# Attention start-up on the sync and tensor queues: earlier stack loads split into query and key halves, and an earlier hand-over from the expert phase

A Trainium2 kernel in raw Bass, reviewed for correctness before it was run.

## The reference

~~~python
import numpy as np
import jax
import jax.numpy as jnp
def _softmax(x, axis=-1):
    return jax.nn.softmax(x, axis=axis)
def _gelu(x):
    return jax.nn.gelu(x, approximate=True)
def _silu(x):
    return jax.nn.silu(x)
def _sigmoid(x):
    return jax.nn.sigmoid(x)
def _layernorm(x, axis=-1, eps=1e-05):
    m = jnp.mean(x, axis=axis, keepdims=True)
    v = jnp.var(x, axis=axis, keepdims=True)
    return (x - m) / jnp.sqrt(v + eps)
def _scatter_add(tgt, idx, src, axis=0):
    return tgt.at[idx].add(src)
def _segment_sum(src, seg, n):
    return jax.ops.segment_sum(src, seg, n)
kernel_name = 'mk_recurrent_d1_jaxref_r4_e8a0e9'
def setup_inputs(seed: int=0):
    np.random.seed(seed)
    _w = jnp.asarray
    def _L0_attn_setup():
        import jax, jax.numpy as jnp
        import numpy as np
        N_HEAD = 16
        WINDOW = 128
        CAUSAL = False
        def _window_attention(x, w_in, b_in, w_out, b_out):
            B, T, D = x.shape
            H = N_HEAD
            hd = D // H
            scale = 1.0 / jnp.sqrt(jnp.float32(hd))
            qkv = jnp.einsum('btd,ed->bte', x, w_in) + b_in
            q, k, v = jnp.split(qkv, 3, axis=-1)
            q = q.reshape(B, T, H, hd).transpose(0, 2, 1, 3)
            k = k.reshape(B, T, H, hd).transpose(0, 2, 1, 3)
            v = v.reshape(B, T, H, hd).transpose(0, 2, 1, 3)
            scores = jnp.einsum('bhqd,bhkd->bhqk', q, k) * scale
            idx = jnp.arange(T)
            diff = idx[:, None] - idx[None, :]
            if CAUSAL:
                allowed = (diff >= 0) & (diff <= WINDOW)
            else:
                allowed = jnp.abs(diff) <= WINDOW
            NEG = jnp.float32(-1e+30)
            scores = jnp.where(allowed[None, None, :, :], scores, NEG)
            attn = jax.nn.softmax(scores, axis=-1)
            ctx = jnp.einsum('bhqk,bhkd->bhqd', attn, v)
            ctx = ctx.transpose(0, 2, 1, 3).reshape(B, T, D)
            out = jnp.einsum('btd,ed->bte', ctx, w_out) + b_out
            return x + out
        key = jax.random.key(seed)
        ks = jax.random.split(key, 5)
        B, T, D = (1, 1024, 256)
        x = jax.random.normal(ks[0], (B, T, D), dtype=jnp.float32)
        w_in = jax.random.normal(ks[1], (3 * D, D), dtype=jnp.float32) * 0.02
        b_in = jax.random.normal(ks[2], (3 * D,), dtype=jnp.float32) * 0.02
        w_out = jax.random.normal(ks[3], (D, D), dtype=jnp.float32) * 0.02
        b_out = jax.random.normal(ks[4], (D,), dtype=jnp.float32) * 0.02
        return {'x': x, 'w_in': w_in, 'b_in': b_in, 'w_out': w_out, 'b_out': b_out}
    _L0_attn_in = _L0_attn_setup()
    def _L0_ffn_setup():
        import jax, jax.numpy as jnp
        import numpy as np
        B, S, H, I, E = (2, 1024, 256, 128, 8)
        key = jax.random.key(seed)
        ks = jax.random.split(key, 5)
        scale_h = 1.0 / np.sqrt(H)
        scale_i = 1.0 / np.sqrt(I)
        return {'hidden_states': jax.random.normal(ks[0], (B, S, H), dtype=jnp.float32), 'gate_w': jax.random.normal(ks[1], (E, H), dtype=jnp.float32) * scale_h, 'w_gate': jax.random.normal(ks[2], (E, I, H), dtype=jnp.float32) * scale_h, 'w_up': jax.random.normal(ks[3], (E, I, H), dtype=jnp.float32) * scale_h, 'w_down': jax.random.normal(ks[4], (E, H, I), dtype=jnp.float32) * scale_i}
    _L0_ffn_in = _L0_ffn_setup()
    _d = {'L0_attn_x': _L0_attn_in['x'], 'L0_attn_w_in': _L0_attn_in['w_in'], 'L0_attn_b_in': _L0_attn_in['b_in'], 'L0_attn_w_out': _L0_attn_in['w_out'], 'L0_attn_b_out': _L0_attn_in['b_out'], 'L0_ffn_gate_w': _L0_ffn_in['gate_w'], 'L0_ffn_w_gate': _L0_ffn_in['w_gate'], 'L0_ffn_w_up': _L0_ffn_in['w_up'], 'L0_ffn_w_down': _L0_ffn_in['w_down']}
    _x0 = _d['L0_attn_x']
    _d['L0_attn_x'] = jax.random.normal(jax.random.fold_in(jax.random.key(seed), 1), (16, 512, 256), dtype=_x0.dtype)
    del _x0
    return _d
def reference(L0_attn_x, L0_attn_w_in, L0_attn_b_in, L0_attn_w_out, L0_attn_b_out, L0_ffn_gate_w, L0_ffn_w_gate, L0_ffn_w_up, L0_ffn_w_down):
    def _L0_attn_ref(x, w_in, b_in, w_out, b_out):
        import jax, jax.numpy as jnp
        import numpy as np
        N_HEAD = 16
        WINDOW = 128
        CAUSAL = False
        def _window_attention(x, w_in, b_in, w_out, b_out):
            B, T, D = x.shape
            H = N_HEAD
            hd = D // H
            scale = 1.0 / jnp.sqrt(jnp.float32(hd))
            qkv = jnp.einsum('btd,ed->bte', x, w_in) + b_in
            q, k, v = jnp.split(qkv, 3, axis=-1)
            q = q.reshape(B, T, H, hd).transpose(0, 2, 1, 3)
            k = k.reshape(B, T, H, hd).transpose(0, 2, 1, 3)
            v = v.reshape(B, T, H, hd).transpose(0, 2, 1, 3)
            scores = jnp.einsum('bhqd,bhkd->bhqk', q, k) * scale
            idx = jnp.arange(T)
            diff = idx[:, None] - idx[None, :]
            if CAUSAL:
                allowed = (diff >= 0) & (diff <= WINDOW)
            else:
                allowed = jnp.abs(diff) <= WINDOW
            NEG = jnp.float32(-1e+30)
            scores = jnp.where(allowed[None, None, :, :], scores, NEG)
            attn = jax.nn.softmax(scores, axis=-1)
            ctx = jnp.einsum('bhqk,bhkd->bhqd', attn, v)
            ctx = ctx.transpose(0, 2, 1, 3).reshape(B, T, D)
            out = jnp.einsum('btd,ed->bte', ctx, w_out) + b_out
            return x + out
        return _window_attention(x, w_in, b_in, w_out, b_out)
    def _L0_ffn_ref(hidden_states, gate_w, w_gate, w_up, w_down):
        import jax, jax.numpy as jnp
        import numpy as np
        B, S, H, I, E = (2, 1024, 256, 128, 8)
        b, s, h = hidden_states.shape
        x = hidden_states.reshape(-1, h)
        logits = x @ gate_w.T
        top_v = jnp.max(logits, axis=-1)
        sel = jnp.argmax(logits, axis=-1)
        rw = jax.nn.sigmoid(top_v)
        out = jnp.zeros_like(x)
        n_exp = gate_w.shape[0]
        for e in range(n_exp):
            mask = (sel == e).astype(x.dtype)
            xs = x * (rw * mask)[:, None]
            g = xs @ w_gate[e].T
            u = xs @ w_up[e].T
            out = out + u * jax.nn.silu(g) @ w_down[e].T
        return out.reshape(b, s, h)
    x = L0_attn_x
    xn = _layernorm(x, axis=-1)
    s = _L0_attn_ref(xn, L0_attn_w_in, L0_attn_b_in, L0_attn_w_out, L0_attn_b_out)
    g = _silu(_L0_ffn_ref(xn, L0_ffn_gate_w, L0_ffn_w_gate, L0_ffn_w_up, L0_ffn_w_down))
    x = x + s * g
    return x
_drawn_inputs = setup_inputs
def setup_inputs(seed=0):
    import zlib
    import numpy as np
    out = dict(_drawn_inputs(seed))
    spreads = {}
    factors = {'L0_attn_w_in': 8.0, 'L0_attn_b_in': 8.0, 'L0_attn_w_out': 8.0, 'L0_attn_b_out': 8.0}
    for name, (base, spread) in spreads.items():
        noise = np.random.default_rng([zlib.crc32(name.encode()), seed]).standard_normal(out[name].shape)
        drawn = base * np.exp(spread * noise) if base else spread * noise
        out[name] = jnp.asarray(drawn.astype(out[name].dtype))
    for name, factor in factors.items():
        out[name] = (out[name] * factor).astype(out[name].dtype)
    return out
~~~

## The kernel before

This version passed the check below.

Parts that the change does not touch are left out, as marked.

~~~python
from contextlib import ExitStack
import concourse.bass as bass
from concourse import mybir
ALU = mybir.AluOpType
ACT = mybir.ActivationFunctionType
F32 = mybir.dt.float32
F32R = mybir.dt.float32r
BF16 = mybir.dt.bfloat16
I32 = mybir.dt.int32
U32 = mybir.dt.uint32
AX_X = mybir.AxisListType.X
P = 128
NEG = -1e30
EPS = 1e-5
PRODUCTS = ((0, 0), (0, 1), (1, 0))
def build(nc, x, w_qkv_t, b_in, w_out_t, b_out, gate_t, w_gate_t, w_up_t, w_down_t, out):
    SEQS, T, D = x.shape
    E, _, I = w_gate_t.shape
    HEADS = 16
    HD = D // HEADS
    N = SEQS * T
    TILES = N // P
    QT = T // P
    DC = D // P
    UNIT_HEADS = HEADS // 2
    PAIRS = UNIT_HEADS // 2
    SCALE = 1.0 / HD ** 0.5
    FT = TILES + E
    FG = FT // 4
    ROWS = FT * P
# ... lines 31 to 33 left out
    xn_dram = nc.dram_tensor("xn_scratch", [SEQS, P, QT, D], F32).ap()
    sorted_dram = nc.dram_tensor("sorted_scratch", [ROWS, D], F32).ap()
    y_dram = nc.dram_tensor("expert_out_scratch", [ROWS, D], F32).ap()
    parts_dram = nc.dram_tensor("parts_scratch", [2, 6, P, T], F32).ap()
    with ExitStack() as ctx:
        def sb(name, shape, dt=F32):
            return ctx.enter_context(nc.sbuf_tensor(name, shape, dt))
# ... lines 41 to 69 left out
        pad_position = sb("pad_position", [P, E], I32)
        experts_word = sb("experts_word", [P, FG], I32)
        pos4 = sb("pos4", [P, 2, 4], I32)
        x_in = sb("x_in", [P, 2, QT, D])
# ... lines 74 to 82 left out
        parts = sb("parts", [P, 4, T])
        q_stack = [sb(f"q_stack{c}", [P, UNIT_HEADS, T], F32R) for c in range(2)]
        k_stack = [w_gu[:, 0, c * PAIRS * T:(c + 1) * PAIRS * T].rearrange("p (a t) -> p a t", t=T) for c in range(2)]
        KEY_ROWS = slice(0, 6 * HD)
        MAX_ROWS = slice(6 * HD, 6 * HD + 2)
        v_stage = scores_and_values[:].rearrange("p a n -> p (a n)").rearrange("p (t h d) -> p t h d", t=QT, d=HD)
        x_next = sb("x_next", [P, QT, D])
        v_aug = [sb(f"v_aug{c}", [P, QT, UNIT_HEADS, 32]) for c in range(2)]
        neg_max = sb("neg_max", [P, 2, QT, 4])
        max_parts = sb("max_parts", [P, QT, 4, 2])
        max_t = sb("max_t", [8, T])
        probs = stage[:, 0:16 * 3 * P].rearrange("p (r h q) -> p r h q", r=4, h=4)
        raw = sb("raw", [P, 4, T])
        recip = sb("recip", [P, HEADS])
        ctx_n = sb("ctx_n", [P, QT, HEADS, HD])
        s_sum = sb("s_sum", [P, D])
        gated = x_in[:, 1]
# ... lines 100 to 108 left out
        ps = ctx.enter_context(nc.psum_tensor("ps", [P, 8, T], F32))
        names = """small_loaded weights_loaded weights_split consts_pool x_loaded0 x_loaded1 bn_done stats_done sd_done
            rstd_done xn_done xn_stored0 xn_stored1 rows_turned rows_hi rows_lo logits_done logits_copied logits_turned logits_kept routed route_link
            tanh_done onehot_ready counts_done positions_ready xn_again0 xn_again1 scaled padded pos_copied scattered0
            scattered1 experts_in0 experts_in1 experts_turned experts_hi experts_lo gu_done tanh_g_done act_g_done hid_done hid_turned
            hid_hi hid_lo y_done tanh_y_done y_ready y_stored0 y_stored1 next_loaded next_turned next_hi next_lo proj_done
            parts_hi parts_lo parts_written v_done v_staged v_copied stack_ready0 stack_ready1 s_done s_maxed max_hi
            max_lo max_turned max_evacuated m_ready0 m_ready1 st_done ex_done masked pv_done raw_done
            raw_turned recip_done ctx_done ctx_turned ctx_hi ctx_lo o_done sum_done gated_done residual_loaded
            residual_ready y_gathered out_ready out_stored ones_ready waits_passed""".split()
        sem = {name: ctx.enter_context(nc.semaphore(name)) for name in names}
        def carried(eng):
            eng.sem_inc(sem["waits_passed"], 1)
        def later(i, n):
            return not isinstance(i, int) or i >= n
        def product(dst, lhs, rhs, chunks, mm):
            todo = [(c, a, b) for c in range(chunks) for a, b in PRODUCTS]
            for n, (c, a, b) in enumerate(todo):
                last = mm(dst, lhs(a, c), rhs(b, c), start=(n == 0), stop=(n == len(todo) - 1))
            return last
        class Step:
            def __init__(self, i, c):
                inner = not isinstance(i, int)
                u = 2 * i + c
                self.u = u
# ... lines 134 to 141 left out
        OUTPUT_JOBS = [
# ... lines 143 to 159 left out
        def store_parts(eng, c):
            for n in range(3):
                eng.dma_start(parts_dram[c, 2 * n:2 * n + 2].rearrange("b r t -> r b t"), parts[:, n:n + 2]).then_inc(
                    sem["parts_written"], 16)
        block = ctx.enter_context(nc.Block())
        @block.sync
        def _(sp):
# ... lines 167 to 175 left out
            def load_rows(i, b, first=False):
                if not first:
                    sp.wait_ge(sem["xn_done"], i - 1)
                    carried(sp)
                sp.dma_start(x_in[:, b], x_g[i]).then_inc(sem[f"x_loaded{b}"], 16)
            def store_rows(i, b):
                sp.wait_ge(sem["xn_done"], i + 1)
                carried(sp)
                sp.dma_start(xn_dram[i], xn[:, b]).then_inc(sem[f"xn_stored{b}"], 16)
            load_rows(1, 1, first=True)
            with sp.Fori(0, SEQS // 2 - 1) as pair:
                store_rows(2 * pair, 0)
                load_rows(2 * pair + 2, 0)
                store_rows(2 * pair + 1, 1)
                load_rows(2 * pair + 3, 1)
            store_rows(SEQS - 2, 0)
            store_rows(SEQS - 1, 1)
            sp.wait_ge(sem["weights_split"], 3)
            gu = stage[:, 0:E * DC * 2 * I].rearrange("p (e c g i) -> p g c e i", e=E, c=DC, g=2)
            for g, w in enumerate((w_gate_t, w_up_t)):
                for c in range(DC):
                    sp.dma_start(gu[:, g, c], w[:, c * P:(c + 1) * P, :].rearrange("e p i -> p e i")).then_inc(
                        sem["weights_loaded"], 16)
            dn = stage[:, E * DC * 2 * I:].rearrange("p (e n) -> p e n", e=E)
            sp.dma_start(dn, w_down_t.rearrange("e i n -> i e n")).then_inc(sem["weights_loaded"], 16)
            sp.wait_ge(sem["xn_stored0"], 8 * SEQS)
            sp.wait_ge(sem["xn_stored1"], 8 * SEQS)
            sp.wait_ge(sem["rows_turned"], SEQS)
            sp.dma_start(xn[:, 0], xn_dram[0]).then_inc(sem["xn_again0"], 16)
            sp.dma_start(xn[:, 1], xn_dram[1]).then_inc(sem["xn_again1"], 16)
            sp.dma_start(x_next[:], xn_dram[0]).then_inc(sem["next_loaded"], 16)
            with sp.Fori(1, SEQS // 2) as pair:
                for b in range(2):
                    sp.wait_ge(sem["scaled"], 2 * pair + b - 1)
                    carried(sp)
                    sp.dma_start(xn[:, b], xn_dram[2 * pair + b]).then_inc(sem[f"xn_again{b}"], 16)
            sp.wait_ge(sem["scattered0"], 8 * TILES)
            sp.wait_ge(sem["scattered1"], 8 * TILES)
            sp.wait_ge(sem["padded"], 16 * E)
            xs_dram = sorted_dram.rearrange("(k t p) d -> k p t d", p=P, t=4)
            ys_dram = y_dram.rearrange("(k t p) d -> k p t d", p=P, t=4)
            def experts_load(k, b, first=False):
                if not first:
                    sp.wait_ge(sem["experts_turned"], k - 1)
                    carried(sp)
                sp.dma_start(xs[b], xs_dram[k]).then_inc(sem[f"experts_in{b}"], 16)
            def experts_store(k, b):
                sp.wait_ge(sem["y_ready"], k + 1)
                carried(sp)
                sp.dma_start(ys_dram[k], y_out[b]).then_inc(sem[f"y_stored{b}"], 16)
            experts_load(0, 0, first=True)
            experts_load(1, 1, first=True)
            for k in range(2, 5):
                experts_load(k, k % 2)
            with sp.Fori(0, FG // 2 - 3) as pair:
                for b in range(2):
                    experts_store(2 * pair + b, b)
                    experts_load(2 * pair + b + 5, 1 - b)
            experts_store(FG - 6, 0)
            experts_load(FG - 1, 1)
            for k in range(FG - 5, FG):
                experts_store(k, k % 2)
            def store_maxima(u, g, c):
                sp.wait_ge(sem["max_evacuated"], 2 * u + g + 1)
                carried(sp)
                for h in range(4):
                    stacked = PAIRS * (h % 2) + 2 * g + h // 2
                    sp.dma_start(q_stack[c][MAX_ROWS, stacked, :].bitcast(F32), max_t[2 * h:2 * h + 2, :]).then_inc(
                        sem[f"m_ready{g}"], 16)
            def load_stack(u, g, c):
                src = parts_dram[c].rearrange("b (j d p) t -> j b d (p t)", j=2, d=HD)[:, :, :, 2 * g * T:2 * (g + 1) * T]
                for j in range(2):
                    rows, h = slice(3 * HD * j, 3 * HD * (j + 1)), PAIRS * j + 2 * g
                    for n, dst in enumerate((q_stack[c][rows, h:h + 2, :], k_stack[c][rows, 2 * g:2 * g + 2, :])):
                        sp.dma_start(dst.rearrange("r p t -> r (p t)").bitcast(F32), src[j][3 * n:3 * n + 3]).then_inc(
                            sem[f"stack_ready{g}"], 16)
            sp.wait_ge(sem["parts_written"], 96)
            load_stack(0, 0, 0)
            load_stack(0, 1, 0)
            def step(i, c, has):
                u = has.u
                if has.load_next:
                    sp.wait_ge(sem["next_turned"], 2 * (i + 2))
                    carried(sp)
                    sp.dma_start(x_next[:], xn_dram[i + 2]).then_inc(sem["next_loaded"], 16)
                if isinstance(i, int) and i == -1 and c == 0:
                    for g in range(2):
                        sp.wait_ge(sem[f"stack_ready{g}"], 64)
                        load_stack(1, g, 1)
                if has.maxima_end:
                    store_maxima(u, 1, c)
                if has.project:
                    sp.wait_ge(sem["parts_lo"], 2 * (u + 2) + 2)
                    carried(sp)
                    store_parts(sp, c)
                    sp.wait_ge(sem["parts_written"], 48 * (u + 3))
                    carried(sp)
                    sp.wait_ge(sem["st_done"], 32 * u + 16)
                    carried(sp)
                    sp.wait_ge(sem["stack_ready0"], 64 * (u + 2))
                    carried(sp)
                    load_stack(u + 2, 0, c)
                if has.maxima:
                    store_maxima(u + 1, 0, 1 - c)
                if has.project:
                    sp.wait_ge(sem["st_done"], 32 * u + 32)
                    carried(sp)
                    sp.wait_ge(sem["stack_ready1"], 64 * (u + 2))
                    carried(sp)
                    load_stack(u + 2, 1, c)
                if c == 1 and has.output:
                    sp.wait_ge(sem["out_ready"], 4 * i)
                    carried(sp)
                    sp.dma_start(out_g[i - 1], gated).then_inc(sem["out_stored"], 16)
                if c == 1 and has.probs:
                    if isinstance(i, int) and i == 0:
                        sp.wait_ge(sem["y_stored0"], 8 * FG)
                        sp.wait_ge(sem["y_stored1"], 8 * FG)
                    sp.dma_start(xn[:, 0], xn_dram[i]).then_inc(sem["residual_loaded"], 16)
                    sp.dma_start(x_in[:, 0], x_g[i]).then_inc(sem["residual_loaded"], 16)
            attention(sp, step)
            sp.wait_ge(sem["out_stored"], 16 * SEQS)
        @block.gpsimd
        def _(pool):
            g = nc.gpsimd
            g.memset(ident[:], 0.0)
            g.memset(upper_b[:], 1.0)
            g.memset(mask[:], 0.0)
            g.memset(ones_b[:], 1.0)
            for c in range(2):
                g.memset(q_stack[c][:].bitcast(F32), 0.0)
            g.memset(eps_t[:], EPS).then_inc(sem["consts_pool"], 1)
            pool.wait_ge(sem["consts_pool"], 1)
            g.affine_select(out=ident[:], in_=ident[:], compare_op=ALU.not_equal, fill=1.0, base=0,
                            pattern=[[-1, P]], channel_multiplier=1)
            g.affine_select(out=upper_b[:], in_=upper_b[:], compare_op=ALU.is_gt, fill=0.0, base=0,
                            pattern=[[1, P]], channel_multiplier=-1)
            g.affine_select(out=mask[:, 0], in_=mask[:, 0], compare_op=ALU.is_ge, fill=NEG, base=0,
                            pattern=[[1, P]], channel_multiplier=-1)
            g.affine_select(out=mask[:, 2], in_=mask[:, 2], compare_op=ALU.is_ge, fill=NEG, base=0,
# ... lines 316 to 327 left out
            def scatter(i, b, first=False):
                if not first:
                    pool.wait_ge(sem[f"scattered{b}"], 32 * (i - b))
                    carried(pool)
                g.tensor_copy(pos4[:, b], position[:, bass.ds(i * 4, 4)]).then_inc(sem["pos_copied"], 1)
                pool.wait_ge(sem["pos_copied"], i + 1)
                carried(pool)
                pool.wait_ge(sem["scaled"], i + 1)
                carried(pool)
                for t in range(4):
                    g.indirect_dma_start(out=sorted_dram[:, :], out_offset=rows_at(pos4[:, b, t:t + 1]),
# ... lines 339 to 341 left out
            with pool.Fori(1, SEQS // 2) as pair:
                scatter(2 * pair, 0)
                scatter(2 * pair + 1, 1)
            pool.wait_ge(sem["gu_done"], FG)
            for c in range(2):
                last = g.memset(k_stack[c][P - 32:P].bitcast(F32), 1.0)
            last.then_inc(sem["ones_ready"], 1)
            pool.wait_ge(sem["ones_ready"], 1)
            pool.wait_ge(sem["small_loaded"], 96)
            pool.wait_ge(sem["y_stored0"], 8 * FG)
            pool.wait_ge(sem["y_stored1"], 8 * FG)
            def step(i, c, has):
                u = has.u
                for n in range(8):
                    if has.probs:
                        item = n % 4
                        lo, span = key_span(item)
                        pool.wait_ge(sem["ex_done"], 32 * u + 4 * n + 4)
                        carried(pool)
                        if item > 0:
                            v = probs[:, item, :, 0:P]
# ... lines 363 to 369 left out
                    if n == 1 and has.maxima:
                        if c == 1 or not later(i, 0):
                            pool.wait_ge(sem["v_staged"], 2 * (i + 2))
                            carried(pool)
                        if later(u if isinstance(i, int) else i, 1):
                            pool.wait_ge(sem["pv_done"], 8 * u)
                            carried(pool)
                        half = (1 - c) * UNIT_HEADS
                        g.tensor_copy(v_aug[1 - c][:, :, :, 0:HD],
                                      v_stage[:, :, half:half + UNIT_HEADS, :]).then_inc(sem["v_copied"], 1)
                    if c == 0 and n in (2, 3, 4, 5) and has.output:
                        if n == 2:
                            pool.wait_ge(sem["residual_loaded"], 32 * i)
                            carried(pool)
                        g.tensor_tensor(xn[:, 0, n - 2], xn[:, 0, n - 2], b_o[:], ALU.add).then_inc(
                            sem["residual_ready"], 1)
                    kind, t = OUTPUT_JOBS[c].get(n - 1, none) if n else ((OUTPUT_JOBS[0][7]) if c else none)
                    if kind == "out" and has.output:
                        pool.wait_ge(sem["gated_done"], 4 * (i - 1) + t + 1)
                        carried(pool)
                        g.tensor_tensor(gated[:, t], gated[:, t], x_in[:, 0, t], ALU.add).then_inc(sem["out_ready"], 1)
                    if c == 1 and n >= 6 and has.probs:
                        if n == 6:
                            if later(i, 1):
                                pool.wait_ge(sem["y_gathered"], 64 * i)
                                carried(pool)
                            g.tensor_copy(pos4[:, 0], position[:, bass.ds(i * 4, 4)]).then_inc(sem["pos_copied"], 1)
                            pool.wait_ge(sem["pos_copied"], SEQS + i + 1)
                            carried(pool)
                            if later(i, 1):
                                pool.wait_ge(sem["gated_done"], 4 * i)
                                carried(pool)
                        for t in (0, 1) if n == 6 else (2, 3):
                            g.indirect_dma_start(out=y_in[:, t, :], out_offset=None, in_=y_dram[:, :],
                                                 in_offset=rows_at(pos4[:, 0, t:t + 1])).then_inc(sem["y_gathered"], 16)
            attention(pool, step)
        @block.scalar
        def _(act):
# ... lines 408 to 446 left out
            def part_hi(w, c, n, first=False):
                act.wait_ge(sem["proj_done"], 2 * w + n + 1)
                if n == 0 and not first:
                    act.wait_ge(sem["parts_written"], 48 * w)
                col = 2 * n + c
                a.activation(parts[:, 1 + n].bitcast(F32R), ps[:, 7, :], ACT.Identity,
# ... lines 453 to 456 left out
            for w in range(2):
# ... lines 458 to 460 left out
                store_parts(act, w)
            act.wait_ge(sem["parts_written"], 96)
            def two_banks(b):
                return ps[:, b:b + 2, :].rearrange("p b (t n) -> p (b t) n", t=2)
            def experts_hi(k, b, first=False):
                act.wait_ge(sem["experts_turned"], k + 1)
                if not first:
                    act.wait_ge(sem["gu_done"], k - 1)
                a.activation(xt[b][:, 0], ps[:, 0:2, :], ACT.Copy).then_inc(sem["experts_hi"], 1)
            def gate_tanh(k, first=False):
                act.wait_ge(sem["gu_done"], k + 1)
                if not first:
                    act.wait_ge(sem["hid_done"], k)
                a.activation(tanh_g, two_banks(2)[:, :, 0:I], ACT.Tanh, scale=0.5).then_inc(sem["tanh_g_done"], 1)
            def hid_hi(k, first=False):
# ... lines 476 to 479 left out
            def result_tanh(k, first=False):
                act.wait_ge(sem["y_done"], k + 1)
                if not first:
                    act.wait_ge(sem["y_ready"], k)
                a.activation(tanh_y, two_banks(5), ACT.Tanh, scale=0.5).then_inc(sem["tanh_y_done"], 1)
            experts_hi(0, 0, first=True)
# ... lines 486 to 541 left out
        def _(dve):
# ... lines 543 to 550 left out
            for c in range(2):
                v.memset(v_aug[c][:], 1.0)
            def split(dst, src):
                link(v.tensor_copy(dst(0), src))
                return v.tensor_tensor(dst(1), src, dst(0).bitcast(F32), ALU.subtract)
# ... lines 556 to 727 left out
            def gate(k, first=False):
# ... lines 729 to 734 left out
                v.scalar_tensor_tensor(out=hid, in0=act_g, scalar=0.5, in1=two_banks(2)[:, :, I:2 * I], op0=ALU.mult,
                                       op1=ALU.mult).then_inc(sem["hid_done"], 1)
            def result(k, b, first=False):
                dve.wait_ge(sem["tanh_y_done"], k + 1)
                if not first:
                    dve.wait_ge(sem[f"y_stored{b}"], 8 * (k - b))
                v.scalar_tensor_tensor(out=y_out[b], in0=tanh_y, scalar=1.0, in1=two_banks(5), op0=ALU.add,
                                       op1=ALU.mult).then_inc(sem["y_ready"], 1)
            experts_lo(0, 0)
            experts_lo(1, 1)
# ... lines 745 to 765 left out
            def step(i, c, has):
# ... lines 767 to 776 left out
                def evacuate_maxima(w, g):
                    m = 2 * w + g
                    dve.wait_ge(sem["max_turned"], m + 1)
                    if not isinstance(m, int) or m > 0:
                        dve.wait_ge(sem[f"m_ready{1 - g}"], 64 * (w + g))
                    v.tensor_copy(max_t[:], ps[0:8, 7, :]).then_inc(sem["max_evacuated"], 1)
                def row_max(n):
                    head, tile = n // 4, n % 4
# ... lines 785 to 788 left out
                    v.tensor_tensor_reduce(out=ps[:, n % 3, 0:span * P], in0=ps[:, n % 3, 0:span * P],
                                           in1=mask[:, first:first + span].rearrange("p b k -> p (b k)"),
                                           scale=-1.0, scalar=-NEG, op0=ALU.add, op1=ALU.min,
                                           accum_out=neg_max[:, head // 4, tile, head % 4:head % 4 + 1]).then_inc(
                        sem["s_maxed"], 1)
                for n in range(8):
# ... lines 795 to 816 left out
                    kind, t = OUTPUT_JOBS[c].get(n, none)
                    done = 4 * (i - 1) + t if kind and has.output else 0
                    if kind == "turn" and has.output:
                        view = ps[:, 3, :].rearrange("p (h d) -> p h d", d=32)
                        dve.wait_ge(sem["raw_turned"], done + 1)
                        v.reciprocal(recip[:], view[:, :, HD]).then_inc(sem["recip_done"], 1)
                        dve.wait_ge(sem["recip_done"], done + 1)
                        if t == 0 and later(i, 2):
                            dve.wait_ge(sem["ctx_turned"], done)
                        v.tensor_tensor(ctx_n[:, t], view[:, :, 0:HD],
                                        recip[:].unsqueeze(2).to_broadcast([P, HEADS, HD]), ALU.mult).then_inc(
                            sem["ctx_done"], 1)
                    if kind == "back" and has.output:
# ... lines 830 to 845 left out
        def _(pe):
# ... lines 847 to 863 left out
            def logits_back(i, b, first=False):
                pe.wait_ge(sem["logits_copied"], i + 1)
                carried(pe)
                if not first:
                    pe.wait_ge(sem["logits_kept"], i - 1)
                    carried(pe)
                for t in range(QT):
                    last = tr(ps[:, 6 + b, t * E:(t + 1) * E], logits_t[0:E, b, t * P:(t + 1) * P], ident[0:E, 0:E])
# ... lines 872 to 941 left out
            def front_products(k, b, first=False):
                e = experts_of(k)
                pe.wait_ge(sem["experts_lo"], k + 1)
                if not first:
                    pe.wait_ge(sem["hid_done"], k)
                for t in range(4):
                    last = product(ps[:, 2 + t // 2, (t % 2) * 2 * I:(t % 2 + 1) * 2 * I],
                                   lambda a, c: xt[b][:, a, c, t * P:(t + 1) * P],
                                   lambda a, c: w_gu[:, a, bass.ds(e[t] * (DC * 2 * I) + c * 2 * I, 2 * I)], DC, mm)
                last.then_inc(sem["gu_done"], 1)
            def back_turn(k, first=False):
                pe.wait_ge(sem["hid_done"], k + 1)
                if not first:
                    pe.wait_ge(sem["hid_lo"], k)
# ... lines 956 to 958 left out
            def back_products(k, first=False):
                e = experts_of(k)
                pe.wait_ge(sem["hid_lo"], k + 1)
                if not first:
                    pe.wait_ge(sem["y_ready"], k)
                for t in range(4):
                    last = product(ps[:, 5 + t // 2, (t % 2) * D:(t % 2 + 1) * D],
                                   lambda a, c: hid_t[:, a, t * P:(t + 1) * P],
                                   lambda a, c: w_dn[:, a, bass.ds(e[t] * D, D)], 1, mm)
                last.then_inc(sem["y_done"], 1)
            front_turn(0, 0, first=True)
            front_turn(1, 1)
            front_products(0, 0, first=True)
            front_turn(2, 0)
            back_turn(0, first=True)
            front_products(1, 1)
            back_products(0, first=True)
            front_turn(3, 1)
            back_turn(1)
            with pe.Fori(1, FG // 2 - 1) as pair:
                for b in range(2):
                    k = 2 * pair + b
                    front_products(k, b)
                    back_products(k - 1)
                    front_turn(k + 2, b)
                    back_turn(k)
            for b, k in enumerate((FG - 2, FG - 1)):
                front_products(k, b)
                back_products(k - 1)
                back_turn(k)
            back_products(FG - 1)
            pe.wait_ge(sem["y_ready"], FG)
            def step(i, c, has):
                u = has.u
                def turn_maxima(w, g):
                    pe.wait_ge(sem["max_lo"], 2 * w + g + 1)
                    for t in range(QT):
                        last = tr(ps[0:8, 7, t * P:(t + 1) * P], max_parts[:, t].rearrange("p h l -> p (h l)"), ident[:])
                    last.then_inc(sem["max_turned"], 1)
                def spare_job(n):
                    if has.project and n == 0:
                        if c == 0:
                            pe.wait_ge(sem["next_lo"], 2 * (i + 2))
                        else:
                            pe.wait_ge(sem["v_staged"], 2 * (i + 2))
                        project(u + 2, c, 0)
                    if has.maxima_end and n == 1:
                        if has.project:
                            pe.wait_ge(sem["parts_lo"], 2 * (u + 2) + 1)
                        else:
                            pe.wait_ge(sem["max_evacuated"], 2 * u + 1)
                        turn_maxima(u, 1)
                    if has.project and n == 2:
                        if has.maxima_end:
                            pe.wait_ge(sem["max_evacuated"], 2 * u + 2)
                        else:
                            pe.wait_ge(sem["parts_lo"], 2 * (u + 2) + 1)
                        project(u + 2, c, 1)
                    if has.project and c == 0 and n == 3:
                        pe.wait_ge(sem["parts_lo"], 2 * (u + 2) + 2)
                        project_values(i + 1, 0)
                    if has.turn and n == 3:
                        pe.wait_ge(sem["parts_lo"], 2 * (u + 2) + 2)
                        turn_next(2 * (i + 2), 0)
                    if has.maxima and n == 4:
# ... lines 1024 to 1027 left out
                        elif has.project:
                            pe.wait_ge(sem["parts_lo"], 2 * (u + 2) + 2)
                        else:
                            pe.wait_ge(sem["max_evacuated"], 2 * u + 2)
                        turn_maxima(u + 1, 0)
                    if has.project and c == 0 and n == 5:
                        if has.maxima:
                            pe.wait_ge(sem["max_evacuated"], 2 * (u + 1) + 1)
                        else:
                            pe.wait_ge(sem["v_staged"], 2 * (i + 1) + 1)
                        project_values(i + 1, 1)
                    if has.turn and n == 5:
                        pe.wait_ge(sem["max_evacuated"], 2 * (u + 1) + 1)
                        turn_next(2 * (i + 2) + 1, 1)
                def output_job(n):
# ... lines 1043 to 1046 left out
                    if kind == "turn":
                        if t == 0:
                            pe.wait_ge(sem["raw_done"], 4 * i)
                            if later(i, 2):
                                pe.wait_ge(sem["sum_done"], done)
                        else:
                            pe.wait_ge(sem["ctx_done"], done)
                        for g in range(4):
                            last = tr(ps[:, 3, g * P:(g + 1) * P], raw[:, g, t * P:(t + 1) * P], ident[:])
                        last.then_inc(sem["raw_turned"], 1)
                    elif kind == "back":
                        if t == 0:
                            pe.wait_ge(sem["ctx_done"], 4 * i)
                        else:
                            pe.wait_ge(sem["sum_done"], done)
                        flat = ctx_n[:, t].rearrange("p h d -> p (h d)")
                        for ch in range(DC):
                            last = tr(ps[:, 3, ch * P:(ch + 1) * P], flat[:, ch * P:(ch + 1) * P], ident[:])
                        last.then_inc(sem["ctx_turned"], 1)
                    else:
                        pe.wait_ge(sem["ctx_lo"], done + 1)
                        product(ps[:, 3, 0:D], lambda a, ch: ctx_t[:, a, ch, :], lambda a, ch: w_o[:, a, ch, :], DC,
                                mm).then_inc(sem["o_done"], 1)
                def scores_t(n, h):
                    g, item = n // 4, n % 4
                    lo, span = key_span(item)
                    pair, j = 2 * g + h // 2, h % 2
                    e = 4 * n + h
                    if item == 0 and h == 0:
                        pe.wait_ge(sem[f"m_ready{g}"], 64 * (u + 1))
                    if not isinstance(i, int) or 32 * u + e >= 2:
                        pe.wait_ge(sem["ex_done"], 32 * u + e - 1)
                    mm(ps[:, 4 + e % 2, 0:span * P], k_stack[c][0:MAX_ROWS.stop, pair, item * P:(item + 1) * P],
                       q_stack[c][0:MAX_ROWS.stop, PAIRS * j + pair, lo * P:(lo + span) * P], start=True,
                       stop=True).then_inc(sem["st_done"], 1)
                def scores(n):
                    head, tile = n // 4, n % 4
                    pair, j = head // 2, head % 2
                    lo, span = key_span(tile)
                    if n % 16 == 0:
                        pe.wait_ge(sem[f"stack_ready{head // 4}"], 64 * (u + 2))
                    if not isinstance(i, int) or 32 * (u + 1) + n >= 3:
                        pe.wait_ge(sem["s_maxed"], 32 * (u + 1) + (n - 2 if n >= 2 else n - 1))
                    mm(ps[:, n % 3, 0:span * P], q_stack[1 - c][KEY_ROWS, PAIRS * j + pair, tile * P:(tile + 1) * P],
                       k_stack[1 - c][KEY_ROWS, pair, lo * P:(lo + span) * P], start=True, stop=True).then_inc(
                        sem["s_done"], 1)
                def context(w, half, n):
                    g, item = n // 4, n % 4
                    lo, span = key_span(item)
                    pe.wait_ge(sem["masked"], 8 * w + n + 1)
                    if item == 0:
                        if not isinstance(i, int) or 2 * w + g > 0:
                            pe.wait_ge(sem["raw_done"], 2 * w + g)
                        if g == 0:
                            pe.wait_ge(sem["v_copied"], w + 1)
                    for h in range(4):
                        last = mm(ps[32 * h:32 * h + 32, 6, lo * P:(lo + span) * P], v_aug[half][:, item, 4 * g + h, :],
                                  probs[:, item, h, 0:span * P], start=(item == 0), stop=(item == QT - 1),
                                  tile_position=(0, 32 * h), skip_group_check=True)
                    last.then_inc(sem["pv_done"], 1)
                def score_items(n, h):
                    if has.probs:
                        scores_t(n, h)
                    if has.maxima:
                        scores(4 * n + h)
                for n in range(8):
                    score_items(n, 0)
                    score_items(n, 1)
                    spare_job(n)
                    score_items(n, 2)
                    score_items(n, 3)
                    if n == 0 and has.probs_end:
                        context(u - 1, 1 - c, 7)
                    elif n > 0 and has.probs:
                        context(u, c, n - 1)
                    output_job(n)
            pe.wait_ge(sem["ones_ready"], 1)
            attention(pe, step)
def kernel(**inputs):
    import numpy as np
    import concourse.bacc as bacc
    from concourse.bass_utils import run_bass_kernel_spmd
    get = {k: np.asarray(v) for k, v in inputs.items()}
    def by_unit(a):
        qk, v = a[:512], a[512:]
        qk = qk.reshape((2, 2, 4, 2, 16) + a.shape[1:])
        qk = np.moveaxis(qk, 2, 4).reshape((512,) + a.shape[1:])
        return np.concatenate([qk, v])
    arrays = {
        "x": get["L0_attn_x"],
        "w_qkv_t": by_unit(get["L0_attn_w_in"]).T,
        "b_in": by_unit(get["L0_attn_b_in"]),
        "w_out_t": get["L0_attn_w_out"].T,
        "b_out": get["L0_attn_b_out"],
        "gate_t": get["L0_ffn_gate_w"].T,
        "w_gate_t": get["L0_ffn_w_gate"].transpose(0, 2, 1),
# ... lines 1143 to 1147 left out
    args = [nc.dram_tensor(k, list(a.shape), mybir.dt.from_np(a.dtype), kind="ExternalInput").ap()
            for k, a in arrays.items()]
    shape = list(arrays["x"].shape)
    args.append(nc.dram_tensor("out", shape, F32, kind="ExternalOutput").ap())
# ... lines 1152 to 1155 left out
~~~

## The change

The change shortens the gap between the expert phase and the first attention unit. Query stacks have their own memory, so all four query loads are issued as soon as the parts are in DRAM. Key stacks alias `w_gu`, so the first unit's keys are fetched once the last expert front product is done, ahead of the last two expert stores. The tensor engine starts the first scores after `hid_done` and waits for `y_ready` only before unit 0's probabilities, which need the remaining PSUM banks.

~~~diff
--- before.py
+++ after.py
@@ -208,8 +208,26 @@
                 for b in range(2):
                     sp.wait_ge(sem["scaled"], 2 * pair + b - 1)
                     carried(sp)
                     sp.dma_start(xn[:, b], xn_dram[2 * pair + b]).then_inc(sem[f"xn_again{b}"], 16)
+            def store_maxima(u, g, c):
+                sp.wait_ge(sem["max_evacuated"], 2 * u + g + 1)
+                carried(sp)
+                for h in range(4):
+                    stacked = PAIRS * (h % 2) + 2 * g + h // 2
+                    sp.dma_start(q_stack[c][MAX_ROWS, stacked, :].bitcast(F32), max_t[2 * h:2 * h + 2, :]).then_inc(
+                        sem[f"m_ready{g}"], 16)
+            def load_stack(g, c, n):
+                src = parts_dram[c].rearrange("b (j d p) t -> j b d (p t)", j=2, d=HD)[:, :, :, 2 * g * T:2 * (g + 1) * T]
+                for j in range(2):
+                    rows, h = slice(3 * HD * j, 3 * HD * (j + 1)), PAIRS * j + 2 * g
+                    dst = k_stack[c][rows, 2 * g:2 * g + 2, :] if n else q_stack[c][rows, h:h + 2, :]
+                    sp.dma_start(dst.rearrange("r p t -> r (p t)").bitcast(F32), src[j][3 * n:3 * n + 3]).then_inc(
+                        sem[f"stack_ready{g}"], 16)
+            sp.wait_ge(sem["parts_written"], 96)
+            for c in range(2):
+                for g in range(2):
+                    load_stack(g, c, 0)
             sp.wait_ge(sem["scattered0"], 8 * TILES)
             sp.wait_ge(sem["scattered1"], 8 * TILES)
             sp.wait_ge(sem["padded"], 16 * E)
             xs_dram = sorted_dram.rearrange("(k t p) d -> k p t d", p=P, t=4)
@@ -232,37 +250,24 @@
                     experts_store(2 * pair + b, b)
                     experts_load(2 * pair + b + 5, 1 - b)
             experts_store(FG - 6, 0)
             experts_load(FG - 1, 1)
-            for k in range(FG - 5, FG):
+            for k in range(FG - 5, FG - 2):
                 experts_store(k, k % 2)
-            def store_maxima(u, g, c):
-                sp.wait_ge(sem["max_evacuated"], 2 * u + g + 1)
-                carried(sp)
-                for h in range(4):
-                    stacked = PAIRS * (h % 2) + 2 * g + h // 2
-                    sp.dma_start(q_stack[c][MAX_ROWS, stacked, :].bitcast(F32), max_t[2 * h:2 * h + 2, :]).then_inc(
-                        sem[f"m_ready{g}"], 16)
-            def load_stack(u, g, c):
-                src = parts_dram[c].rearrange("b (j d p) t -> j b d (p t)", j=2, d=HD)[:, :, :, 2 * g * T:2 * (g + 1) * T]
-                for j in range(2):
-                    rows, h = slice(3 * HD * j, 3 * HD * (j + 1)), PAIRS * j + 2 * g
-                    for n, dst in enumerate((q_stack[c][rows, h:h + 2, :], k_stack[c][rows, 2 * g:2 * g + 2, :])):
-                        sp.dma_start(dst.rearrange("r p t -> r (p t)").bitcast(F32), src[j][3 * n:3 * n + 3]).then_inc(
-                            sem[f"stack_ready{g}"], 16)
-            sp.wait_ge(sem["parts_written"], 96)
-            load_stack(0, 0, 0)
-            load_stack(0, 1, 0)
+            sp.wait_ge(sem["gu_done"], FG)
+            load_stack(0, 0, 1)
+            load_stack(1, 0, 1)
+            experts_store(FG - 2, 0)
+            experts_store(FG - 1, 1)
             def step(i, c, has):
                 u = has.u
                 if has.load_next:
                     sp.wait_ge(sem["next_turned"], 2 * (i + 2))
                     carried(sp)
                     sp.dma_start(x_next[:], xn_dram[i + 2]).then_inc(sem["next_loaded"], 16)
                 if isinstance(i, int) and i == -1 and c == 0:
                     for g in range(2):
-                        sp.wait_ge(sem[f"stack_ready{g}"], 64)
-                        load_stack(1, g, 1)
+                        load_stack(g, 1, 1)
                 if has.maxima_end:
                     store_maxima(u, 1, c)
                 if has.project:
                     sp.wait_ge(sem["parts_lo"], 2 * (u + 2) + 2)
@@ -273,17 +278,19 @@
                     sp.wait_ge(sem["st_done"], 32 * u + 16)
                     carried(sp)
                     sp.wait_ge(sem["stack_ready0"], 64 * (u + 2))
                     carried(sp)
-                    load_stack(u + 2, 0, c)
+                    load_stack(0, c, 0)
+                    load_stack(0, c, 1)
                 if has.maxima:
                     store_maxima(u + 1, 0, 1 - c)
                 if has.project:
                     sp.wait_ge(sem["st_done"], 32 * u + 32)
                     carried(sp)
                     sp.wait_ge(sem["stack_ready1"], 64 * (u + 2))
                     carried(sp)
-                    load_stack(u + 2, 1, c)
+                    load_stack(1, c, 0)
+                    load_stack(1, c, 1)
                 if c == 1 and has.output:
                     sp.wait_ge(sem["out_ready"], 4 * i)
                     carried(sp)
                     sp.dma_start(out_g[i - 1], gated).then_inc(sem["out_stored"], 16)
@@ -986,9 +993,9 @@
                 front_products(k, b)
                 back_products(k - 1)
                 back_turn(k)
             back_products(FG - 1)
-            pe.wait_ge(sem["y_ready"], FG)
+            pe.wait_ge(sem["hid_done"], FG)
             def step(i, c, has):
                 u = has.u
                 def turn_maxima(w, g):
                     pe.wait_ge(sem["max_lo"], 2 * w + g + 1)
@@ -1083,9 +1090,10 @@
                     head, tile = n // 4, n % 4
                     pair, j = head // 2, head % 2
                     lo, span = key_span(tile)
                     if n % 16 == 0:
-                        pe.wait_ge(sem[f"stack_ready{head // 4}"], 64 * (u + 2))
+                        first_unit = isinstance(u, int) and u == -1
+                        pe.wait_ge(sem[f"stack_ready{head // 4}"], 96 if first_unit else 64 * (u + 2))
                     if not isinstance(i, int) or 32 * (u + 1) + n >= 3:
                         pe.wait_ge(sem["s_maxed"], 32 * (u + 1) + (n - 2 if n >= 2 else n - 1))
                     mm(ps[:, n % 3, 0:span * P], q_stack[1 - c][KEY_ROWS, PAIRS * j + pair, tile * P:(tile + 1) * P],
                        k_stack[1 - c][KEY_ROWS, pair, lo * P:(lo + span) * P], start=True, stop=True).then_inc(
@@ -1108,8 +1116,10 @@
                     if has.probs:
                         scores_t(n, h)
                     if has.maxima:
                         scores(4 * n + h)
+                if isinstance(i, int) and i == 0 and c == 0:
+                    pe.wait_ge(sem["y_ready"], FG)
                 for n in range(8):
                     score_items(n, 0)
                     score_items(n, 1)
                     spare_job(n)
~~~

## The check

The check is the build for the chip, then a run in the instruction-level simulator with its race detector on. The run must end, and the outputs must be finite and agree with the reference within bounds. The ways it can end:

A. it passes
B. a data race: two accesses to the same memory (SBUF, PSUM or DRAM) that nothing orders, a PSUM bank conflict among them
C. a semaphore race: a wait that different increments can meet, or an increment or clear that is not ordered with a wait and can change what the wait sees
D. deadlock or hang: instructions wait on each other for ever, whether the build finds the cycle, the simulator stops, or the run times out
E. NaN or inf turns up in an output or on the way
F. wrong values: finite, but they differ from the reference by more than the check allows
G. a read of memory that was never written or still holds another tile's data, or an access out of bounds
H. the build refuses the kernel: no space, an operand or instruction that the hardware rules do not allow, or a check of the builder such as low-precision accumulation
I. the chip stops the program with an error

## The review, before the run

**stack_ready0/1 (highest risk).** Each `load_stack(g, c, n)` issues two DMAs, so it adds 32 to `stack_ready{g}`. For each g, SP issues:
- queries c=0: +32
- queries c=1: +32
- keys c=0, after `gu_done`: +32
- keys c=1, in `step(-1, 0)`: +32, total 128

PE's first-unit wait is now 96. It is meant to stand for both query loads plus keys c=0.

The old code put `sp.wait_ge(sem[f"stack_ready{g}"], 64)` before the second unit's load. The new branch calls `load_stack(g, 1, 1)` with no wait on `stack_ready`. Between keys c=0 and keys c=1, SP waits only on `y_ready` (the last two stores) and perhaps `next_turned`. Neither depends on the key DMAs landing. Nothing on SP follows PE's 96 wait either.

All 128 increments can therefore be outstanding together, and any 96 of them satisfy PE. One legal set is both query loads plus keys c=1, with keys c=0 still in flight. PE would then read `k_stack[0]` early.

Sharing one SP queue is no cure. The Trainium skill's DMA page says completion is not FIFO per issuing engine and asks for one semaphore per in-flight slot. `experts_in0/1` and `xn_stored0/1` follow that rule, and the steady state waits for `stack_ready0 >= 64 * (u + 2)` before each reload. In simulated time keys c=0 probably land first, because the tail of the expert pipeline lies between. A detector working from ordering does not accept that. A wait for 96 before the c=1 key load would close it.

**Later stack counts.** At u=0, PE waits for 128. SP also waits for 128 before adding 64, and PE's next wait is 192. These are sound.

**parts_dram reuse.** SP's first `store_parts` into `parts_dram[0]` used to follow SP's own wait for 64. It is now ordered through PE's waits, `project` and `parts_lo`. Among PE's `stack_ready1` waits, only the doubtful 96 stands before it.

**q_stack early write.** It is a separate allocation, zeroed at the start and never zeroed again, so expert scratch cannot live there. The Pool memset comes before `ident`, which PE needs for `rows_turned`, and SP waits on that. `parts_written >= 96` covers both units' DRAM parts. Safe.

**k_stack over w_gu.** SP waits for `gu_done >= FG` before the key loads, so the last reader of `w_gu` has finished. Pool's ones go to rows 96–127 and the loads to rows 0–95. Safe.

**Deadlock.** FG is 18. Stores 13–15 are issued before the `gu_done` wait. `result(16)` needs store 14 and `result(17)` needs store 15. Front product 17 needs neither store 16 nor store 17. The earlier `parts_written` wait depends only on work that ACT already finishes before its expert phase. No cycle.

**PSUM hand-over.** Scores 0, 1 and 2 use banks 0, 1 and 2.
- Banks 0 and 1 were drained before `experts_lo` reached FG, which the last front product waited for.
- Bank 2 is released by `hid_done >= FG`.
- Score 3 waits on `s_maxed`, and DVE reaches its first row maximum only after its last `result`.
- Banks 5 and 6 still hold expert results, but probabilities start at u=0, behind the moved `y_ready >= FG`.

Safe.

**Shapes and numerics.** `src[j][3*n:3*n+3]` with n=0 for queries and n=1 for keys matches the old enumerate. Row slices, pair slices and dtype views are unchanged, and no arithmetic changed.

**Least trust:** the unguarded `load_stack(g, 1, 1)` against PE's `96 if first_unit`.

Chances: A 14%, B 9%, C 70%, D 2%, E 1%, F 1%, G 2%, H 1%, I 0%.

Forecast: C

## The result

The version failed with a semaphore race.

~~~text
SemaphoreRace: SP (I-250) increments semaphore 161:stack_ready0 from 96 to 112 and is not ordered after PE (I-6452)'s wait for it >= 96, which can be met by SP (I-152) (incremented it to 16), SP (I-153) (incremented it to 32), SP (I-156) (incremented it to 48), SP (I-157) (incremented it to 64), SP (I-237) (incremented it to 80), SP (I-238) (incremented it to 96) and also by SP (I-153) (incremented it to 32), SP (I-156) (incremented it to 48), SP (I-157) (incremented it to 64), SP (I-237) (incremented it to 80), SP (I-238) (incremented it to 96) and this update: on hardware the wait may pass after either.
~~~

## The repair

A later version passed the same check. Against the failing version:

~~~diff
--- before.py
+++ after.py
@@ -109,19 +109,19 @@
         ps = ctx.enter_context(nc.psum_tensor("ps", [P, 8, T], F32))
         names = """small_loaded weights_loaded weights_split consts_pool x_loaded0 x_loaded1 bn_done stats_done sd_done
             rstd_done xn_done xn_stored0 xn_stored1 rows_turned rows_hi rows_lo logits_done logits_copied logits_turned logits_kept routed route_link
             tanh_done onehot_ready counts_done positions_ready xn_again0 xn_again1 scaled padded pos_copied scattered0
             scattered1 experts_in0 experts_in1 experts_turned experts_hi experts_lo gu_done tanh_g_done act_g_done hid_done hid_turned
             hid_hi hid_lo y_done tanh_y_done y_ready y_stored0 y_stored1 next_loaded next_turned next_hi next_lo proj_done
             parts_hi parts_lo parts_written v_done v_staged v_copied stack_ready0 stack_ready1 s_done s_maxed max_hi
             max_lo max_turned max_evacuated m_ready0 m_ready1 st_done ex_done masked pv_done raw_done
             raw_turned recip_done ctx_done ctx_turned ctx_hi ctx_lo o_done sum_done gated_done residual_loaded
-            residual_ready y_gathered out_ready out_stored ones_ready waits_passed""".split()
+            residual_ready y_gathered out_ready out_stored ones_ready first_queries_ready waits_passed""".split()
         sem = {name: ctx.enter_context(nc.semaphore(name)) for name in names}
         def carried(eng):
             eng.sem_inc(sem["waits_passed"], 1)
         def later(i, n):
             return not isinstance(i, int) or i >= n
         def product(dst, lhs, rhs, chunks, mm):
             todo = [(c, a, b) for c in range(chunks) for a, b in PRODUCTS]
             for n, (c, a, b) in enumerate(todo):
                 last = mm(dst, lhs(a, c), rhs(b, c), start=(n == 0), stop=(n == len(todo) - 1))
@@ -210,29 +210,29 @@
                     carried(sp)
                     sp.dma_start(xn[:, b], xn_dram[2 * pair + b]).then_inc(sem[f"xn_again{b}"], 16)
             def store_maxima(u, g, c):
                 sp.wait_ge(sem["max_evacuated"], 2 * u + g + 1)
                 carried(sp)
                 for h in range(4):
                     stacked = PAIRS * (h % 2) + 2 * g + h // 2
                     sp.dma_start(q_stack[c][MAX_ROWS, stacked, :].bitcast(F32), max_t[2 * h:2 * h + 2, :]).then_inc(
                         sem[f"m_ready{g}"], 16)
-            def load_stack(g, c, n):
+            def load_stack(g, c, n, done=None):
                 src = parts_dram[c].rearrange("b (j d p) t -> j b d (p t)", j=2, d=HD)[:, :, :, 2 * g * T:2 * (g + 1) * T]
                 for j in range(2):
                     rows, h = slice(3 * HD * j, 3 * HD * (j + 1)), PAIRS * j + 2 * g
                     dst = k_stack[c][rows, 2 * g:2 * g + 2, :] if n else q_stack[c][rows, h:h + 2, :]
                     sp.dma_start(dst.rearrange("r p t -> r (p t)").bitcast(F32), src[j][3 * n:3 * n + 3]).then_inc(
-                        sem[f"stack_ready{g}"], 16)
+                        done or sem[f"stack_ready{g}"], 16)
             sp.wait_ge(sem["parts_written"], 96)
             for c in range(2):
                 for g in range(2):
-                    load_stack(g, c, 0)
+                    load_stack(g, c, 0, sem["first_queries_ready"])
             sp.wait_ge(sem["scattered0"], 8 * TILES)
             sp.wait_ge(sem["scattered1"], 8 * TILES)
             sp.wait_ge(sem["padded"], 16 * E)
             xs_dram = sorted_dram.rearrange("(k t p) d -> k p t d", p=P, t=4)
             ys_dram = y_dram.rearrange("(k t p) d -> k p t d", p=P, t=4)
             def experts_load(k, b, first=False):
                 if not first:
                     sp.wait_ge(sem["experts_turned"], k - 1)
                     carried(sp)
@@ -260,39 +260,40 @@
             experts_store(FG - 1, 1)
             def step(i, c, has):
                 u = has.u
                 if has.load_next:
                     sp.wait_ge(sem["next_turned"], 2 * (i + 2))
                     carried(sp)
                     sp.dma_start(x_next[:], xn_dram[i + 2]).then_inc(sem["next_loaded"], 16)
                 if isinstance(i, int) and i == -1 and c == 0:
                     for g in range(2):
+                        sp.wait_ge(sem[f"stack_ready{g}"], 32)
                         load_stack(g, 1, 1)
                 if has.maxima_end:
                     store_maxima(u, 1, c)
                 if has.project:
                     sp.wait_ge(sem["parts_lo"], 2 * (u + 2) + 2)
                     carried(sp)
                     store_parts(sp, c)
                     sp.wait_ge(sem["parts_written"], 48 * (u + 3))
                     carried(sp)
                     sp.wait_ge(sem["st_done"], 32 * u + 16)
                     carried(sp)
-                    sp.wait_ge(sem["stack_ready0"], 64 * (u + 2))
+                    sp.wait_ge(sem["stack_ready0"], 64 * (u + 1))
                     carried(sp)
                     load_stack(0, c, 0)
                     load_stack(0, c, 1)
                 if has.maxima:
                     store_maxima(u + 1, 0, 1 - c)
                 if has.project:
                     sp.wait_ge(sem["st_done"], 32 * u + 32)
                     carried(sp)
-                    sp.wait_ge(sem["stack_ready1"], 64 * (u + 2))
+                    sp.wait_ge(sem["stack_ready1"], 64 * (u + 1))
                     carried(sp)
                     load_stack(1, c, 0)
                     load_stack(1, c, 1)
                 if c == 1 and has.output:
                     sp.wait_ge(sem["out_ready"], 4 * i)
                     carried(sp)
                     sp.dma_start(out_g[i - 1], gated).then_inc(sem["out_stored"], 16)
                 if c == 1 and has.probs:
                     if isinstance(i, int) and i == 0:
@@ -1085,20 +1086,23 @@
                         pe.wait_ge(sem["ex_done"], 32 * u + e - 1)
                     mm(ps[:, 4 + e % 2, 0:span * P], k_stack[c][0:MAX_ROWS.stop, pair, item * P:(item + 1) * P],
                        q_stack[c][0:MAX_ROWS.stop, PAIRS * j + pair, lo * P:(lo + span) * P], start=True,
                        stop=True).then_inc(sem["st_done"], 1)
                 def scores(n):
                     head, tile = n // 4, n % 4
                     pair, j = head // 2, head % 2
                     lo, span = key_span(tile)
                     if n % 16 == 0:
-                        first_unit = isinstance(u, int) and u == -1
-                        pe.wait_ge(sem[f"stack_ready{head // 4}"], 96 if first_unit else 64 * (u + 2))
+                        if isinstance(u, int) and u == -1:
+                            pe.wait_ge(sem["first_queries_ready"], 128)
+                            pe.wait_ge(sem[f"stack_ready{head // 4}"], 32)
+                        else:
+                            pe.wait_ge(sem[f"stack_ready{head // 4}"], 64 * (u + 1))
                     if not isinstance(i, int) or 32 * (u + 1) + n >= 3:
                         pe.wait_ge(sem["s_maxed"], 32 * (u + 1) + (n - 2 if n >= 2 else n - 1))
                     mm(ps[:, n % 3, 0:span * P], q_stack[1 - c][KEY_ROWS, PAIRS * j + pair, tile * P:(tile + 1) * P],
                        k_stack[1 - c][KEY_ROWS, pair, lo * P:(lo + span) * P], start=True, stop=True).then_inc(
                         sem["s_done"], 1)
                 def context(w, half, n):
                     g, item = n // 4, n % 4
                     lo, span = key_span(item)
                     pe.wait_ge(sem["masked"], 8 * w + n + 1)
~~~

## Which parts matter

Each of these was run through the same check:

- only the part of the repair at lines 269 to 269 (from `load_stack(g, 1, 1)`) of the failing version: failed with a semaphore race ("SemaphoreRace: SP (I-251) waits for semaphore $161 stack_ready0 >= 32, which can be met by SP (I-152) (incremented it to 16), SP (I-153) (incremented it to 32) and also by SP (I-237) (incremented it to 80), SP (I-238) (incremented it to 96): on hardware the wait may pass after either.")
- the repair without its part at lines 225 to 229 (from `sem[f"stack_ready{g}"], 16)`) of the failing version: failed with a semaphore race ("SemaphoreRace: SP (I-251) waits for semaphore $161 stack_ready0 >= 32, which can be met by SP (I-152) (incremented it to 16), SP (I-153) (incremented it to 32) and also by SP (I-237) (incremented it to 80), SP (I-238) (incremented it to 96): on hardware the wait may pass after either.")
- the repair without its part at lines 280 to 280 (from `sp.wait_ge(sem["stack_ready0"], 64 * (u + 2))`) of the failing version: deadlocked ("DeadlockException: Deadlock detected! / simulate(): machine quiescent with 5 timeline(s) still parked — deadlock: /   core 0 I-1664: parked on SemWait { wait: SyncWait { sync_type: semaphore, id: 171, ant_name: Some("st_done"), wait_mode: sem_ge_imm, wait_value: Some(33), wait_reg: None }, receive_overhead_ns: 4 }")
- the repair without its part at lines 289 to 1095 (from `sp.wait_ge(sem["stack_ready1"], 64 * (u + 2))`) of the failing version: deadlocked ("DeadlockException: Deadlock detected! / simulate(): machine quiescent with 37 timeline(s) still parked — deadlock: /   core 0 I-1585: parked on SemWait { wait: SyncWait { sync_type: semaphore, id: 151, ant_name: Some("next_turned"), wait_mode: sem_ge_imm, wait_value: Some(3), wait_reg: None }, receive_overhead_ns: 8 }")
- only the part of the repair at lines 118 to 118 (from `residual_ready y_gathered out_ready out_stored ones_ready waits_passed`) of the failing version: failed with a semaphore race, as before
- only the part of the repair at lines 219 to 219 (from `def load_stack(g, c, n):`) of the failing version: failed with a semaphore race, as before

## Why

Each `load_stack(g, c, n)` issues two DMAs (`for j in range(2)`), each adding 16 to `stack_ready{g}`. In the failing version group 0 receives, in SP's code order:

- queries c=0: 32 (I-152, I-153)
- queries c=1: 32 (I-156, I-157), total 64
- keys c=0, after `gu_done`: 32 (I-237, I-238), total 96
- keys c=1, in the first attention step: 32, total 128. I-250 is the first of these two.

PE's first-unit wait, `96 if first_unit else 64 * (u + 2)`, means the first six DMAs. The change removed `sp.wait_ge(sem[f"stack_ready{g}"], 64)` from in front of the second unit's load. SP therefore issues I-250 with no wait on the earlier loads' completions and none on anything PE does after its wait for 96. Seven increments of 16 can be outstanding, and any six make 96. The message gives one such set: without I-152, with I-250. In the simulated run the count did go in the planned order, since I-250 took it from 96 to 112. The checker objects because no wait enforces that order.

The old code was sound. Only 64 was issued per group before SP waited for 64, so each value SP waited for was the total issued so far, and the later increments came only behind those waits.

The repair removes the cause; it does not merely quiet the check.

- The eight first query DMAs move to `first_queries_ready`, and PE waits for all 128 of it. Nothing else increments it.
- `stack_ready{g}` then carries only the 32 of keys c=0 until SP's `sp.wait_ge(sem[f"stack_ready{g}"], 32)` passes. Keys c=1 follow that wait, so PE's wait for 32 can only mean keys c=0.
- The later thresholds drop to `64 * (u + 1)`, because the first 64 per group no longer counts there.

The part runs bear this out. The new SP wait alone, with queries still on `stack_ready`, is itself ambiguous: 32 can come from I-152 and I-153 or from I-237 and I-238. The repair without lines 225 to 229 stops at the same place. The semaphore's name and the new parameter are plumbing; either alone leaves the race as before. No run shows the repair without the SP wait. By the counts, keys c=1 could then meet PE's 32 (not run).

The thresholds are needed because of the new semaphore. With line 280 left as it was, SP at u=0 waits for 128 where only 64 has been issued. In code order that wait stands before SP's `store_maxima(u + 1, 0, 1 - c)`. PE's `scores_t` for unit 1 waits for its `m_ready0`, so `st_done` stops at 32. That agrees with the parked wait for 33, whose issuer is in lines left out. With lines 289 to 1095 left as they were, PE asks 96 of a count that stands at 64. SP's next increments come later in code order, behind `st_done`, which PE would have to raise after that wait. How the printed `next_turned` wait for 3 hangs on this is not fully visible.

The moved `y_ready` wait, `hid_done >= FG`, the early key loads and the store order are unchanged in the passing version, so none of them is a fault by itself.

A smaller repair would put `sp.wait_ge(sem[f"stack_ready{g}"], 96)` before `load_stack(g, 1, 1)` and keep the failing version's thresholds. The counts support it, but it was not run.

## On a chip

The fault is real on a chip: the Trainium skill's DMA page says completion is not FIFO per issuing engine, and reports stale reads measured when two in-flight DMAs shared a semaphore. PE could then read `k_stack[0]` while it still holds old `w_gu` bytes, giving wrong scores. The last two expert stores and their `y_ready` waits lie between the key loads and should make this unlikely in practice; no chip run is shown.

## The review in hindsight

The review forecast C and named the exact pair, `load_stack(g, 1, 1)` against `96 if first_unit`. The deciding step was listing every increment of `stack_ready{g}` in SP's order, up to 128, and then asking which SP wait stood between the sixth and seventh DMA. It noticed that the removed `sp.wait_ge(sem[f"stack_ready{g}"], 64)` had stood before the second unit's load, and that `y_ready` and `next_turned` say nothing about key DMAs.

It also judged that simulated time would probably land the increments in order while the checker would still object. The message's 96 to 112 agrees.

The set it gave as an example (both query loads plus keys c=1) differs from the tool's, but "any 96 of them satisfy PE" covers both. Its proposed cure, a wait for 96, was not run. The run with a wait for 32 in that place shows that the value matters: 32 is less than the 96 issued so far on that semaphore, so different DMAs can meet it. By the same count a wait for 96 there can mean only the first six DMAs.

## What to carry to other kernels

When a change splits or hoists DMA loads that share one counting semaphore, list every increment in issue order and compare each wait's value with the total that can have been issued when it passes. If more can have been issued than the wait asks for, and the issuer was ordered neither behind that full count (by its own wait or through another engine that waited for it) nor behind the wait itself, the count no longer says which loads landed; issuing from one queue does not help. Check for a wait for the full total before more is issued. If the hoisted loads get their own semaphore, make the same check for the loads that still share the old one (the repair here did both), and lower every later threshold that counted the moved loads: here, leaving either of two parts of that unlowered deadlocked.
